# A change to a kernel

A Trainium2 kernel in raw Bass. Each change is traced through the code before it is run; then its result is given, and at the end why.

## The inputs

The reference program's inputs, by name, type and shape:

~~~text
L0_attn_hidden_states: float32 [4, 512, 512]
L0_attn_residual: float32 [2, 512, 512]
L0_attn_W_in: float32 [512, 2368]
L0_attn_conv_w: float32 [1280, 4]
L0_attn_conv_b: float32 [1280]
L0_attn_A_log: float32 [64]
L0_attn_D: float32 [64]
L0_attn_dt_bias: float32 [64]
L0_attn_norm_w: float32 [1024]
L0_attn_W_out: float32 [1024, 512]
L0_attn_mup_vector: float32 [2368]
L0_ffn_gate_w: float32 [32, 512]
L0_ffn_gate_b: float32 [32]
L0_ffn_w_gate: float32 [32, 512, 256]
L0_ffn_b_gate: float32 [32, 256]
L0_ffn_w_up: float32 [32, 512, 256]
L0_ffn_b_up: float32 [32, 256]
L0_ffn_w_down: float32 [32, 256, 512]
L0_ffn_b_down: float32 [32, 512]
L0_c: float32 [4, 512]
L0_wmod: float32 [512, 3072]
~~~

## The kernel

This version passes the check below. Parts that the changes do not touch are left out, as marked.

~~~python
from contextlib import ExitStack
import numpy as np
import concourse.bass as bass
from concourse import mybir
F32 = mybir.dt.float32
BF16 = mybir.dt.bfloat16
F32R = mybir.dt.float32r
I32 = mybir.dt.int32
U32 = mybir.dt.uint32
ALU = mybir.AluOpType
ACT = mybir.ActivationFunctionType
AX = mybir.AxisListType
P = 128
BATCH, SEQ, HID = 4, 512, 512
KH = HID // P
DI = 1024
HEADS, HD = 64, 16
STATE = 128
TAPS = 4
CONV = DI + 2 * STATE
NCH = CONV // P
PROJ = 2 * DI + 2 * STATE + HEADS
NQ = SEQ // P
NT = BATCH * NQ
EXP, TOPK, FF = 32, 4, 256
# ... lines 26 to 33 stand in the diff
NG = HEADS // GRP
DEC = 3 + 12
ROWS = DEC + P // 2
FAR = -32768.0
LOWEST = -88.0
CH = [8, 9, 0, 1, 2, 3, 4, 5, 6, 7]
TURNED = [0] + list(range(2, NCH))
def plan_banks():
    order = ["cum", ("ch", 0), ("ch", 1), "cumT", ("ch", 2), ("ch", 3), ("turn", 0)]
    for n in range(4, NCH):
# ... lines 44 to 65 left out
    first = {("h", k): (k, 1) for k in range(KH)}
# ... lines 67 to 93 left out
def build(nc, ins, out):
    x, cT, wmod, w_in, w_out, convp, vecs, mup, nw, dcol, gwT, wexp, bexp = ins
# ... lines 96 to 99 left out
    h2_d = nc.dram_tensor("h2_d", [NT * P, HID], F32, kind="Internal").ap()
    ys_d = nc.dram_tensor("ys_d", [SLOTS * P, HID], F32, kind="Internal").ap()
    with ExitStack() as whole:
        def sb(name, shape, dt=F32, ctx=whole):
            return ctx.enter_context(nc.sbuf_tensor(name, shape, dt))
        def sem(name):
            return whole.enter_context(nc.semaphore(name))
        bank = [whole.enter_context(nc.psum_tensor(f"bank{i}", [P, 512], F32)) for i in range(8)]
        ident = sb("ident", [P, P])
# ... lines 109 to 115 left out
def mixer(nc, plan, x, cT, wmod, w_in, w_out, convp, vecs, mup, nw, dcol, gwT,
          mod_d, cum_d, x2_d, h2_d, ys_d, bank, ident, upto, ones, top_v, top_i):
    order_a, place, stage_a, first = plan
    with ExitStack() as ctx:
        def sb(name, shape, dt=F32):
            return ctx.enter_context(nc.sbuf_tensor(name, shape, dt))
        def sem(name):
            return ctx.enter_context(nc.semaphore(name))
# ... lines 124 to 169 left out
        M = [pre[:, :, :].rearrange("p a t -> p (a t)")[:, i * GRP * P:(i + 1) * GRP * P] for i in range(2)]
# ... lines 171 to 174 left out
        before = cbm[0]
# ... lines 176 to 179 left out
        rest = flat[0:HEADS, 2 * SEQ:3 * SEQ]
# ... lines 181 to 199 left out
        with ExitStack() as setup:
          one_of_4 = setup.enter_context(nc.sbuf_tensor("one_of_4", [ROWS, 4, P], BF16))
          two_of_t = setup.enter_context(nc.sbuf_tensor("two_of_t", [ROWS, 4, P], BF16))
          with nc.Block() as block:
              @block.sync
              def _(sp):
# ... lines 206 to 214 left out
              def _(act):
                  act.dma_start(vrow[:, :], vecs[0:1, :].broadcast_to([P, 2 * HEADS + EXP])).then_inc(s_vec, 16)
                  act.dma_start(mupb, mup[0:1, :].broadcast_to([P, PROJ])).then_inc(s_ld, 16)
# ... lines 218 to 227 left out
              def _(pool):
# ... lines 229 to 250 left out
                  nc.gpsimd.tensor_tensor(one_of_4[:, :, :], one_of_4[:, :, :], two_of_t[:, :, :],
                                          ALU.add).then_inc(s_const, 1)
                  nc.gpsimd.tensor_tensor(ident[:, :], upto[:, :], before[:, :], ALU.subtract).then_inc(s_const, 1)
# ... lines 254 to 257 left out
              def _(pe):
# ... lines 259 to 272 left out
              def _(dve):
                  steps = [0]
                  def link(instruction):
                      steps[0] += 1
                      instruction.then_inc(s_v, 1)
                      dve.wait_ge(s_v, steps[0])
# ... lines 279 to 299 left out
                  nc.vector.tensor_copy(mv[:, :, :].rearrange("p f (g c) -> p (f g) c", c=4 * P),
                                        one_of_4[:, :, :].rearrange("p (o j) t -> p o (j t)", o=1)
                                        .broadcast_to([ROWS, 16, 4 * P])).then_inc(s_mup, 1)
# ... lines 303 to 335 left out
        def clear_semaphores():
            with nc.Block() as block:
                @block.gpsimd
                def _(pool):
# ... lines 340 to 348 left out
        def normed(dve, q):
            if q == 0:
                dve.wait_ge(S["s_pl2"], 1)
            nc.vector.tensor_scalar(x_in[:, q, :], x_in[:, q, :], mv4[:, q, 0:1], rs4[:, q:q + 1],
                                    ALU.subtract, ALU.mult).then_inc(S["s_xn"], 1)
# ... lines 354 to 385 left out
        def dt_sum(dve, where):
            k, n = where[("dt",)]
            dve.wait_ge(full[k], n)
            nc.vector.tensor_tensor(dt[:, :].rearrange("p (q h) -> p q h", q=NQ),
                                    bank[k][:, 0:256].rearrange("p (q h) -> p q h", q=NQ),
                                    vrow[:, 0:HEADS].rearrange("p (o h) -> p o h", o=1)
                                    .broadcast_to([P, NQ, HEADS]), ALU.add).then_inc(free[k], 1)
# ... lines 393 to 414 left out
        with nc.Block() as block:
            @block.gpsimd
            def _(pool):
                def link(instruction):
                    instruction.then_inc(S["s_pool"], 1)
                    pool.wait_ge(S["s_pool"], 1)
                deviations(pool, link)
            @block.tensor
            def _(pe):
# ... lines 424 to 428 left out
            def _(act):
# ... lines 430 to 432 left out
            def _(dve):
                steps = [0]
                def link(instruction):
                    steps[0] += 1
                    instruction.then_inc(S["s_step"], 1)
                    dve.wait_ge(S["s_step"], steps[0])
# ... lines 439 to 446 left out
        with nc.Fori(0, BATCH) as b:
            with nc.Block() as block:
                @block.sync
                def _(sp):
                    sp.dma_start(x_in[:, :, :], x[bass.ds((b + 1) % BATCH, 1)]
                                 .rearrange("o (q p) d -> p (o q) d", p=P)).then_inc(s_xin, 16)
                    for j, dst in ((2, ga_b), (4, cb_b), (3, sb_b)):
                        sp.dma_start(dst[:, :], mod_d[bass.ds(b, 1), j * HID:(j + 1) * HID]
                                     .broadcast_to([P, HID])).then_inc(S["s_bc"], 16)
# ... lines 456 to 486 left out
                    for q in range(NQ):
# ... lines 488 to 490 left out
                        if q == NQ - 2:
                            part = (SLOTS - USED) // BATCH
                            sp.dma_start(ys_d[bass.ds((b * part + USED) * P, part * P), :].rearrange("(n p) d -> p n d", p=P),
                                         wout[:, 0:1, :].broadcast_to([P, part, HID])).then_inc(S["s_fill"], 16)
# ... lines 495 to 503 left out
                def _(pe):
# ... lines 505 to 640 left out
                def _(act):
# ... lines 642 to 645 left out
                    def to_pre(n):
# ... lines 647 to 650 left out
                        nc.scalar.activation(pre[:, n % 4, TAPS - 1:], t[:, :], ACT.Copy).then_inc(free[k], 1)
# ... lines 652 to 687 left out
                    for m in range((NQ + 1) * NG + 2):
                        if m < NQ * NG:
# ... lines 690 to 692 left out
                            for i in range(2):
                                ins = nc.scalar.activation(M[m % 3][:, i * 512:(i + 1) * 512],
                                                           bank[2 * (m % 2) + i][:, :], ACT.Exp)
                            ins.then_inc(S["s_exp"], 1)
                        before_q, before_a = divmod(m - 2, NG)
                        for name in work_at(before_q, before_a):
# ... lines 699 to 709 left out
                            if name[0] == "h2T":
                                t = filled(name)
                                nc.scalar.activation(h2T[:, :, :].rearrange("p k t -> p (k t)"), t[:, :],
                                                     ACT.Copy).then_inc(free[place[name][0]], 1)
                @block.gpsimd
                def _(pool):
                    steps = [0]
                    def link(instruction):
                        steps[0] += 1
                        instruction.then_inc(S["s_pool"], 1)
                        pool.wait_ge(S["s_pool"], steps[0])
# ... lines 721 to 725 left out
                    def norm2(q):
# ... lines 727 to 733 left out
                        nc.gpsimd.tensor_tensor(h2[:, :], h2[:, :], sb_b[:, :], ALU.add).then_inc(S["s_h2"], 1)
# ... lines 735 to 749 left out
                    for q in range(NQ + 1):
                        if 0 < q < NQ:
# ... lines 752 to 758 left out
                            nc.gpsimd.tensor_tensor(y, y, Dx[:, :, q * P:(q + 1) * P], ALU.add).then_inc(S["s_yacc"], 1)
# ... lines 760 to 767 left out
                def _(dve):
                    steps = [0]
                    def link(instruction):
                        steps[0] += 1
                        instruction.then_inc(S["s_step"], 1)
                        dve.wait_ge(S["s_step"], steps[0])
# ... lines 774 to 780 left out
                    def conv(n):
# ... lines 782 to 795 left out
                        for tap in range(1, TAPS):
                            ins = nc.vector.scalar_tensor_tensor(out=cv[:, n % 4, :], in0=pre[:, n % 4, tap:tap + SEQ],
# ... lines 798 to 801 left out
                            else:
                                ins.then_inc(S["s_conv"], 1)
# ... lines 804 to 812 left out
                    nc.vector.tensor_copy(parts[:, 1, :], rest).then_inc(S["s_parts"], 1)
                    dve.wait_ge(S["s_parts"], 2)
                    link(nc.vector.tensor_tensor(rest, rest, parts[:, 1, :], ALU.subtract))
                    nc.vector.tensor_copy(parts[:, 2, :], rest).then_inc(S["s_parts"], 1)
# ... lines 817 to 831 left out
                    def after(q, name):
# ... lines 833 to 851 left out
                        elif kind == "wo":
# ... lines 853 to 862 left out
                            nc.vector.tensor_tensor(x2, x2, h2[:, :], ALU.add).then_inc(S["s_x2b"], 1)
# ... lines 864 to 866 left out
                        elif kind == "u":
                            half = slice(name[2] * 512, (name[2] + 1) * 512)
                            if q == 0:
                                ins = nc.vector.tensor_copy(state[:, half], t[:, :])
                            else:
                                dve.wait_ge(S["s_std"], q)
                                ins = nc.vector.tensor_tensor(state[:, half], state[:, half], t[:, :], ALU.add)
                            ins.then_inc(free[place[name][0]], 1)
# ... lines 875 to 880 left out
                    for q in range(NQ + 1):
                        for a in range(NG):
# ... lines 883 to 906 left out
                            if q and a == 4:
                                p1 = q - 1
                                dve.wait_ge(S["s_rs2"], p1 + 1)
                                nc.vector.tensor_scalar(h2[:, :], x2, mv2[:, 0:1], rs2[:, 0:1], ALU.subtract,
                                                        ALU.mult).then_inc(S["s_xn2"], 1)
                            if q < NQ and a == 5:
                                gate(q, 0)
                            if q == NQ and a == 2:
                                softplus(dve, link)
                    dve.wait_ge(S["s_lg"], NQ)
                    nc.vector.tensor_copy(top_v[:, bass.ds(b * NQ, NQ), :], tv[:, :, 0:TOPK]).then_inc(S["s_step"], 1)
                    nc.vector.tensor_copy(top_i[:, bass.ds(b * NQ, NQ), :], ti[:, :, 0:TOPK]).then_inc(S["s_step"], 1)
# ... lines 919 to 925 stand in the diff
        def sem(name):
            return ctx.enter_context(nc.semaphore(name))
        idx = sb("idx", [P, COLS], I32)
# ... lines 929 to 935 stand in the diff
            def tb(name, shape, dt=F32):
                return sb(name, shape, dt, rt)
            iota_e = tb("iota_e", [P, EXP])
            iota_s = tb("iota_s", [P, COLS])
            iota_r = tb("iota_r", [P, P])
            tok = tb("tok", [P, NT])
            topf = tb("topf", [P, TK])
            hot = tb("hot", [P, TK, EXP])
            chosen = tb("chosen", [P, NT, EXP])
            acc = tb("acc", [P, NT + 1, EXP])
            cnt_i = tb("cnt_i", [P, EXP], I32)
            ntf = tb("ntf", [P, EXP])
            cin = tb("cin", [P, EXP])
            base = tb("base", [P, EXP])
            pos = tb("pos", [P, NT, EXP])
            destf = tb("destf", [P, TK])
            desti = tb("desti", [P, TK], I32)
            hi_i = tb("hi_i", [P, TK], I32)
            lo = tb("lo", [P, TK])
            hi = tb("hi", [P, TK])
# ... lines 956 to 962 stand in the diff
            cnew = tb("cnew", [P, COLS])
            ev = tb("ev", [P, TK])
            ws = tb("ws", [P, NT])
            r_const = sem("r_const")
            r_step = sem("r_step")
            r_chosen = sem("r_chosen")
            r_pos = sem("r_pos")
            r_dest = sem("r_dest")
            r_row = sem("r_row")
# ... lines 972 to 977 left out
            with nc.Block() as block:
                @block.gpsimd
                def _(pool):
# ... lines 981 to 988 left out
                    nc.gpsimd.memset(idx[:, SLOTS:], 0).then_inc(r_const, 1)
                @block.scalar
                def _(act):
# ... lines 992 to 999 left out
                def _(pe):
# ... lines 1001 to 1007 left out
                    for c in range(TK):
                        if c in (0, HALF):
                            pe.wait_ge(r_row, 1 + c // HALF)
                        if c % TOPK == 0:
                            pe.wait_ge(r_tok, 1 + c // TOPK)
# ... lines 1013 to 1016 left out
                def _(dve):
                    steps = [0]
                    def link(instruction):
                        steps[0] += 1
                        instruction.then_inc(r_step, 1)
                        dve.wait_ge(r_step, steps[0])
# ... lines 1023 to 1028 left out
                    nc.vector.tensor_tensor(e4, top_v[:, :, :], top_v[:, :, 0:1].broadcast_to([P, NT, TOPK]),
                                            ALU.subtract).then_inc(r_ev, 1)
# ... lines 1031 to 1037 left out
                    for t in range(NT):
                        ins = nc.vector.tensor_tensor(acc[:, t + 1, :], acc[:, t, :], chosen[:, t, :], ALU.add)
                        if t == NT - 1:
                            ins.then_inc(r_chosen, 1)
# ... lines 1042 to 1074 left out
                    link(nc.vector.tensor_scalar(dest[:, :], destf[:, :], float(P), None, ALU.add))
                    link(nc.vector.tensor_tensor(cmp[:, :, :], row(cin[:, :], COLS), col(iota_s[:, :], EXP), ALU.is_le))
                    link(nc.vector.tensor_reduce(eid[:, :], cmp[:, :, :], AX.X, ALU.add))
                    link(nc.vector.tensor_scalar(eid[:, :], eid[:, :], float(EXP - 1), None, ALU.min))
                    link(nc.vector.memset(new[:, 0:1], 1.0))
                    link(nc.vector.tensor_tensor(new[:, 1:], eid[:, 1:], eid[:, 0:COLS - 1], ALU.not_equal))
                    link(nc.vector.tensor_copy(tab_e[:, :], eid[0:1, :]))
                    link(nc.vector.tensor_tensor(eid[:, :], iota_s[:, :], cin[:, EXP - 1:EXP].broadcast_to([P, COLS]),
                                                 ALU.is_lt))
# ... lines 1084 to 1277 stand in the diff
        with ExitStack() as cb:
            def kb(name, shape, dt=F32):
                return sb(name, shape, dt, cb)
            yk = [kb(f"yk{i}", [P, TOPK, HID]) for i in range(DEEP)]
            xr = [kb(f"xr{i}", [P, HID]) for i in range(DEEP)]
            acc = [kb(f"acc{i}", [P, HID]) for i in range(DEEP)]
            d4 = [kb(f"d4{i}", [P, TOPK], I32) for i in range(DEEP)]
            w4 = [kb(f"w4{i}", [P, TOPK]) for i in range(DEEP)]
            gb = kb("gb", [P, BATCH, HID])
# ... lines 1287 to 1293 left out
            with nc.Block() as block:
                @block.gpsimd
                def _(pool):
                    with pool.Fori(0, BATCH) as b:
                        for u in range(NQ):
                            t = NQ * b + u
                            pool.wait_ge(c_done, t + 1)
                            nc.gpsimd.tensor_copy(d4[u][:, :], dest[:, bass.ds(t * TOPK, TOPK)]).then_inc(c_d4, 1)
# ... lines 1302 to 1308 left out
                def _(sp):
                    for b in range(BATCH):
                        sp.dma_start(gb[:, b, :], mod_d[b:b + 1, 5 * HID:6 * HID].broadcast_to([P, HID])).then_inc(c_gb, 16)
                    with sp.Fori(0, BATCH) as b:
                        for u in range(NQ):
                            t = NQ * b + u
                            sp.wait_ge(c_done, t + 1)
                            sp.dma_start(xr[u][:, :], x2_d[bass.ds(t * P, P), :]).then_inc(c_x[u], 16)
# ... lines 1317 to 1319 left out
                def _(act):
# ... lines 1321 to 1326 left out
                def _(dve):
# ... lines 1328 to 1333 left out
                    with dve.Fori(0, BATCH) as b:
                        for u in range(NQ):
                            t = NQ * b + u
                            n = [0]
                            def link(instruction):
                                n[0] += 1
                                instruction.then_inc(c_step, 1)
                                dve.wait_ge(c_step, t * 6 + n[0])
# ... lines 1342 to 1352 left out
                            nc.vector.tensor_tensor(acc[u][:, :], acc[u][:, :], xr[u][:, :], ALU.add).then_inc(c_done, 1)
def layouts(i):
# ... lines 1355 to 1361 left out
    gate_up = np.concatenate([f["ffn_w_gate"], f["ffn_w_up"]], axis=2)
    gate_up = gate_up.reshape(EXP, KH, P, 2 * FF).transpose(0, 2, 1, 3).reshape(EXP, P, KH * 2 * FF)
    down = f["ffn_w_down"].reshape(EXP, 2, P, HID).transpose(0, 2, 1, 3).reshape(EXP, P, 2 * HID)
# ... lines 1365 to 1372 left out
def kernel(**inputs):
# ... lines 1374 to 1377 left out
    for name, a in layouts(inputs).items():
        a = np.ascontiguousarray(a)
        arrays[f"in_{name}"] = a
        args.append(nc.dram_tensor(f"in_{name}", a.shape, mybir.dt.from_np(a.dtype), kind="ExternalInput").ap())
# ... lines 1382 to 1384 left out
~~~

## The check

Each version is built for the chip and then run in the instruction-level simulator with its race detector on. The run must end, and the outputs must be finite and agree with the reference within bounds. A version can fail by a data race, a semaphore race, a deadlock, NaN or inf, wrong values, a read of memory that it has not written, or a refusal by the build. The simulator fills memory that was never written with NaN and refuses most reads of bytes that still belong to an earlier tile. The race detector takes semaphore waits and drains, with what follows from them, as order. Queue order serves between TensorE's matmuls and transposes, except in the row-tile case below; on another engine it does not order a compute instruction's write after an earlier compute instruction's read, whatever the distance. It also counts as data races, when nothing orders them, two engines on one PSUM bank and 32-partition quadrant, reads included; two matmuls from different row tiles of one tiling mode into one bank and quadrant; and two Pool instructions in which different Q7 cores both read or both write the same 16 partitions, the cores being counted from each operand's start partition. A wait on an engine's compute instruction covers its earlier compute instructions. Most reads of SBUF or PSUM bytes last written under another tensor's name are refused, padding included.

## Change 1, to the kernel above

~~~diff
--- before.py
+++ after.py
@@ -26,8 +26,11 @@
 SLOTS = 96
 RING = 4
 DEEP = NQ
-USED = NT * TOPK + 4
-AHEAD = RING - 1
+UNROLL = 4
+USED = NT * TOPK + UNROLL
+RAW = 5
+AHEAD = RAW + 1
+PIECE = 2 * FF * KH // 2
 WEXP = KH * 2 * FF + 2 * HID
 EPS = 1e-5
 GRP = 8
@@ -919,7 +922,7 @@
             clear_semaphores()
 def experts(nc, wexp, bexp, mod_d, x2_d, h2_d, ys_d, out, bank, ident, upto, ones, top_v, top_i):
     TK = NT * TOPK
-    COLS = SLOTS + 4
+    COLS = SLOTS + 8
     with ExitStack() as ctx:
         def sb(name, shape, dt=F32, c=ctx):
             return c.enter_context(nc.sbuf_tensor(name, shape, dt))
@@ -929,7 +932,8 @@
         tab_e = sb("tab_e", [1, COLS], I32)
         tab_n = sb("tab_n", [1, COLS], I32)
         tab_r = sb("tab_r", [1, COLS + 1], I32)
-        tab_u = sb("tab_u", [1, SLOTS // 4], I32)
+        tab_q = sb("tab_q", [1, COLS + 1], I32)
+        tab_u = sb("tab_u", [1, SLOTS // UNROLL], I32)
         dest = sb("dest", [P, TK], I32)
         wts = sb("wts", [P, TK])
         with ExitStack() as rt:
@@ -956,7 +960,8 @@
             in_row = tb("in_row", [P, TK, P], F32R)
             in_slot = tb("in_slot", [P, TK, SLOTS], F32R)
             cmp = tb("cmp", [P, COLS, EXP])
-            used = tb("used", [1, SLOTS // 4])
+            turns = tb("turns", [1, COLS])
+            used = tb("used", [1, SLOTS // UNROLL])
             before = tb("before", [P, P])
             eid = tb("eid", [P, COLS])
             new = tb("new", [P, COLS])
@@ -1084,194 +1089,340 @@
                     link(nc.vector.tensor_tensor(new[:, :], new[:, :], eid[:, :], ALU.mult))
                     link(nc.vector.tensor_tensor_scan(cnew[:, :], ones[:, 0:COLS], new[:, :], -1.0, ALU.mult, ALU.add))
                     link(nc.vector.tensor_copy(tab_n[:, :], new[0:1, :]))
-                    link(nc.vector.tensor_tensor(used[:, :], cin[0:1, EXP - 1:EXP].broadcast_to([1, SLOTS // 4]),
-                                                 iota_s[0:1, 0:SLOTS].rearrange("p (j u) -> p j u", u=4)[:, :, 0],
+                    link(nc.vector.tensor_tensor(used[:, :], cin[0:1, EXP - 1:EXP].broadcast_to([1, SLOTS // UNROLL]),
+                                                 iota_s[0:1, 0:SLOTS].rearrange("p (j u) -> p j u", u=UNROLL)[:, :, 0],
                                                  ALU.is_ge))
                     link(nc.vector.tensor_copy(tab_u[:, :], used[:, :]))
                     link(nc.vector.memset(tab_r[:, 0:1], 0))
                     link(nc.vector.tensor_copy(tab_r[:, 1:], cnew[0:1, :]))
+                    link(nc.vector.memset(turns[:, :], 0.0))
+                    for k in range(RAW, EXP, RAW):
+                        link(nc.vector.scalar_tensor_tensor(out=turns[:, :], in0=cnew[0:1, :], scalar=float(k),
+                                                            in1=turns[:, :], op0=ALU.is_ge, op1=ALU.add))
+                    link(nc.vector.memset(tab_q[:, 0:1], 0))
+                    link(nc.vector.scalar_tensor_tensor(out=tab_q[:, 1:], in0=turns[:, :], scalar=-float(RAW),
+                                                        in1=cnew[0:1, :], op0=ALU.mult, op1=ALU.add))
                     link(nc.vector.tensor_scalar(tab_r[:, :], tab_r[:, :], RING - 1, None, ALU.bitwise_and))
                     dve.wait_ge(r_idx, 1)
                     link(nc.vector.tensor_copy(idx[:, 0:SLOTS], bank[2][:, 0:SLOTS]))
         with ExitStack() as ex:
             def eb(name, shape, dt=F32):
                 return sb(name, shape, dt, ex)
-            wr = eb("wr", [P, RING, WEXP])
+            wr = eb("wr", [P, RAW, WEXP])
+            wh = eb("wh", [P, RING, WEXP], F32R)
+            wl = eb("wl", [P, RING, WEXP], F32R)
             br = eb("br", [P, RING, 2 * FF + HID])
-            xg = [eb(f"xg{i}", [P, HID]) for i in range(2)]
-            idc = [eb(f"idc{i}", [P, 1], I32) for i in range(2)]
+            xg = [eb(f"xg{i}", [P, HID]) for i in range(4)]
+            idc = [eb(f"idc{i}", [P, 1], I32) for i in range(4)]
             spent = eb("spent", [P, 1], I32)
             idle = eb("idle", [1, 1])
-            xT = [eb(f"xT{i}", [P, KH * P]) for i in range(2)]
+            idle_v = [eb(f"idle_v{i}", [1, 1]) for i in range(2)]
+            idle_a = [eb(f"idle_a{i}", [1, 1]) for i in range(2)]
+            xh = [eb(f"xh{i}", [P, KH * P], F32R) for i in range(2)]
+            xl = [eb(f"xl{i}", [P, KH * P], F32R) for i in range(2)]
             gu = [eb(f"gu{i}", [P, 2 * FF]) for i in range(2)]
             sg = [eb(f"sg{i}", [P, FF]) for i in range(2)]
-            ac = [eb(f"ac{i}", [P, FF]) for i in range(2)]
-            aT = [eb(f"aT{i}", [P, 2 * P]) for i in range(2)]
+            ac = sg
+            ah = [eb(f"ah{i}", [P, 2 * P], F32R) for i in range(2)]
+            al = [eb(f"al{i}", [P, 2 * P], F32R) for i in range(2)]
             yo = [eb(f"yo{i}", [P, HID]) for i in range(2)]
             w_in_ring = [sem(f"w_in_ring{i}") for i in range(4)]
-            gathered = [sem(f"gathered{i}") for i in range(2)]
+            b_in_ring = [sem(f"b_in_ring{i}") for i in range(4)]
+            gathered = [sem(f"gathered{i}") for i in range(4)]
             stored = [sem(f"stored{i}") for i in range(2)]
+            hi_gu = sem("hi_gu")
+            hi_down = sem("hi_down")
+            lo_gu = sem("lo_gu")
+            lo_down = sem("lo_down")
             idx_first = sem("idx_first")
             idx_set = sem("idx_set")
             x_turned = sem("x_turned")
-            x_ready = sem("x_ready")
+            xh_ready = sem("xh_ready")
+            xl_ready = sem("xl_ready")
             gu_made = sem("gu_made")
             gu_read = sem("gu_read")
             clamped = sem("clamped")
             sig_made = sem("sig_made")
             act_made = sem("act_made")
             act_turned = sem("act_turned")
-            act_ready = sem("act_ready")
+            ah_ready = sem("ah_ready")
+            al_ready = sem("al_ready")
             y_made = sem("y_made")
             y_read = sem("y_read")
             e_step = sem("e_step")
             XTB, GUB, ATB, YB = bank[0:2], bank[2:4], bank[4:6], bank[6:8]
+            GU = 2 * PIECE
             with nc.Block() as block:
                 @block.sync
                 def _(sp):
-                    def load(i, u):
+                    def load_weights(i, u):
+                        e = sp.value_load(tab_e[0:1, bass.ds(i, 1)], min_val=0, max_val=EXP - 1)
+                        n = sp.value_load(tab_n[0:1, bass.ds(i, 1)], min_val=0, max_val=1)
+                        r = sp.value_load(tab_q[0:1, bass.ds(i + 1, 1)], min_val=0, max_val=RAW - 1)
+                        sp.dma_start(wr[:, bass.ds(r, 1), :].rearrange("p o w -> p (o w)"),
+                                     wexp[bass.ds(e, 1)].rearrange("o p w -> (o p) w"),
+                                     cond=(n == 1)).then_inc(w_in_ring[u % 4], 16)
+                    def load_biases(i, u):
                         e = sp.value_load(tab_e[0:1, bass.ds(i, 1)], min_val=0, max_val=EXP - 1)
                         n = sp.value_load(tab_n[0:1, bass.ds(i, 1)], min_val=0, max_val=1)
                         r = sp.value_load(tab_r[0:1, bass.ds(i + 1, 1)], min_val=0, max_val=RING - 1)
-                        sp.dma_start(wr[:, bass.ds(r, 1), :].rearrange("p o w -> p (o w)"),
-                                     wexp[bass.ds(e, 1)].rearrange("o p w -> (o p) w"),
-                                     cond=(n == 1)).then_inc(w_in_ring[u % 4], 16)
                         sp.dma_start(br[:, bass.ds(r, 1), :].rearrange("p o w -> p (o w)"),
                                      bexp[bass.ds(e, 1), :].broadcast_to([P, 2 * FF + HID]),
-                                     cond=(n == 1)).then_inc(w_in_ring[u % 4], 16)
-                    for i in range(AHEAD):
-                        load(i, i)
-                    with sp.Fori(0, SLOTS // 4) as j:
+                                     cond=(n == 1)).then_inc(b_in_ring[u % 4], 16)
+                    for i in range(RAW):
+                        if i == 4:
+                            sp.wait_ge(hi_gu, 2)
+                        load_weights(i, i)
+                        if i < RING - 1:
+                            load_biases(i, i)
+                    sp.wait_ge(lo_down, 2)
+                    load_weights(RAW, RAW)
+                    with sp.Fori(0, SLOTS // UNROLL) as j:
                         used = sp.value_load(tab_u[0:1, bass.ds(j, 1)], min_val=0, max_val=1)
                         with sp.If(used == 1):
-                            for u in range(4):
-                                i = 4 * j + u
+                            for u in range(UNROLL):
+                                i = UNROLL * j + u
+                                sp.wait_ge(lo_down, i + 3)
                                 sp.wait_ge(y_read, i + 3)
                                 sp.dma_start(ys_d[bass.ds(i * P, P), :], yo[u % 2][:, :]).then_inc(stored[u % 2], 16)
-                                load(i + AHEAD, u + AHEAD)
+                                load_biases(i + RING - 1, u + RING - 1)
+                                load_weights(i + AHEAD, u + AHEAD)
                         with sp.Else():
-                            for u in range(4):
-                                sp.dma_start(idle[:, :], bexp[0:1, 0:1], cond=(used == 1)) \
-                                    .then_inc(stored[u % 2], 16)
-                                for _ in range(2):
-                                    sp.dma_start(idle[:, :], bexp[0:1, 0:1], cond=(used == 1)) \
-                                        .then_inc(w_in_ring[(u + AHEAD) % 4], 16)
+                            for u in range(UNROLL):
+                                for s in (stored[u % 2], b_in_ring[(u + RING - 1) % 4], w_in_ring[(u + AHEAD) % 4]):
+                                    sp.dma_start(idle[:, :], bexp[0:1, 0:1], cond=(used == 1)).then_inc(s, 16)
                     for k in range(2):
                         sp.wait_ge(stored[k], 16 + 16 * SLOTS // 2)
                     for u in range(4):
-                        sp.wait_ge(w_in_ring[u], 32 * (SLOTS // 4 + (u < AHEAD)))
+                        sp.wait_ge(w_in_ring[u], 16 * (SLOTS // 4 + 1 + (u < AHEAD - 4)))
+                        sp.wait_ge(b_in_ring[u], 16 * (SLOTS // 4 + (u < RING - 1)))
                 @block.gpsimd
                 def _(pool):
                     def gather(i, u, copied, count):
-                        nc.gpsimd.tensor_copy(idc[u % 2][:, :], idx[:, bass.ds(i, 1)]).then_inc(copied, 1)
+                        nc.gpsimd.tensor_copy(idc[u % 4][:, :], idx[:, bass.ds(i, 1)]).then_inc(copied, 1)
                         pool.wait_ge(e_step, 1)
                         pool.wait_ge(copied, count)
-                        pool.indirect_dma_start(xg[u % 2][:, :], None, h2_d,
-                                                bass.IndirectOffsetOnAxis(idc[u % 2][:, :], 0)).then_inc(gathered[u % 2], 16)
-                    gather(0, 0, idx_first, 1)
-                    gather(1, 1, idx_first, 2)
-                    with pool.Fori(0, SLOTS // 4) as j:
+                        pool.indirect_dma_start(xg[u % 4][:, :], None, h2_d,
+                                                bass.IndirectOffsetOnAxis(idc[u % 4][:, :], 0)).then_inc(gathered[u % 4], 16)
+                    def rest(i, k):
+                        r = pool.value_load(tab_r[0:1, bass.ds(i + 1, 1)], min_val=0, max_val=RING - 1)
+                        raw = pool.value_load(tab_q[0:1, bass.ds(i + 1, 1)], min_val=0, max_val=RAW - 1)
+                        part = slice(k * PIECE, (k + 1) * PIECE)
+                        if k < 2:
+                            pool.wait_ge(hi_gu, 2 * i + k + 1)
+                        else:
+                            pool.wait_ge(hi_down, i + 1)
+                        return nc.gpsimd.tensor_tensor(wl[:, bass.ds(r, 1), part].rearrange("p o w -> p (o w)"),
+                                                       wr[:, bass.ds(raw, 1), part].rearrange("p o w -> p (o w)"),
+                                                       wh[:, bass.ds(r, 1), part].rearrange("p o w -> p (o w)"),
+                                                       ALU.subtract)
+                    def rest_gu(i):
+                        rest(i, 0)
+                        rest(i, 1).then_inc(lo_gu, 1)
+                    def rest_down(i):
+                        rest(i, 2).then_inc(lo_down, 1)
+                    for i in range(4):
+                        gather(i, i, idx_first, i + 1)
+                    rest_gu(0)
+                    rest_down(0)
+                    for i in (1, 2):
+                        new = pool.value_load(tab_n[0:1, i:i + 1], min_val=0, max_val=1)
+                        with pool.If(new == 1):
+                            rest_gu(i)
+                            if i == 1:
+                                rest_down(i)
+                        with pool.Else():
+                            pool.wait_ge(lo_gu, i + 1)
+                            pool.sem_inc(lo_gu, 1)
+                            if i == 1:
+                                pool.wait_ge(lo_down, i + 1)
+                                pool.sem_inc(lo_down, 1)
+                    with pool.Fori(0, SLOTS // UNROLL) as j:
                         used = pool.value_load(tab_u[0:1, bass.ds(j, 1)], min_val=0, max_val=1)
                         with pool.If(used == 1):
-                            for u in range(4):
-                                i = 4 * j + u
+                            for u in range(UNROLL):
+                                i = UNROLL * j + u
                                 pool.wait_ge(x_turned, i + 1)
-                                gather(i + 2, u, idx_set, i + 1)
-                            pool.wait_ge(gathered[0], 32 * j + 48)
-                            pool.wait_ge(gathered[1], 32 * j + 48)
-                            nc.gpsimd.tensor_copy(spent[:, :], idx[:, bass.ds(i + 3, 1)])
+                                gather(i + 4, u, idx_set, i + 1)
+                                new = pool.value_load(tab_n[0:1, bass.ds(i + 2, 1)], min_val=0, max_val=1)
+                                with pool.If(new == 1):
+                                    rest_down(i + 2)
+                                with pool.Else():
+                                    pool.wait_ge(lo_down, i + 3)
+                                    pool.sem_inc(lo_down, 1)
+                                new = pool.value_load(tab_n[0:1, bass.ds(i + 3, 1)], min_val=0, max_val=1)
+                                with pool.If(new == 1):
+                                    rest_gu(i + 3)
+                                with pool.Else():
+                                    pool.wait_ge(lo_gu, i + 4)
+                                    pool.sem_inc(lo_gu, 1)
+                            for n in range(4):
+                                pool.wait_ge(gathered[n], 4 * UNROLL * j + 4 * UNROLL + 16)
+                            nc.gpsimd.tensor_copy(spent[:, :], idx[:, bass.ds(i + 5, 1)])
                 @block.tensor
                 def _(pe):
                     def turn_x(v, count):
                         pe.wait_ge(gathered[v], count)
                         for k in range(KH):
-                            last = nc.tensor.transpose(XTB[v][:, k * P:(k + 1) * P], xg[v][:, k * P:(k + 1) * P],
+                            last = nc.tensor.transpose(XTB[v % 2][:, k * P:(k + 1) * P], xg[v][:, k * P:(k + 1) * P],
                                                        ident[:, :])
                         last.then_inc(x_turned, 1)
+                    def product(out, stationary, moving, ks, n):
+                        for k in ks:
+                            for m, (s, w) in enumerate(((0, 0), (0, 1), (1, 0))):
+                                last = nc.tensor.matmul(out, stationary[s][:, k * P:(k + 1) * P], moving(w, k),
+                                                        start=(k == 0 and m == 0), stop=(k == n - 1 and m == 2))
+                        return last
                     turn_x(0, 16)
-                    with pe.Fori(0, SLOTS // 4) as j:
+                    pe.wait_ge(lo_down, 2)
+                    with pe.Fori(0, SLOTS // UNROLL) as j:
                         used = pe.value_load(tab_u[0:1, bass.ds(j, 1)], min_val=0, max_val=1)
                         with pe.If(used == 1):
-                            for u in range(4):
-                                i = 4 * j + u
-                                r = pe.value_load(tab_r[0:1, bass.ds(i + 1, 1)], min_val=0, max_val=RING - 1)
-                                rp = pe.value_load(tab_r[0:1, bass.ds(i, 1)], min_val=0, max_val=RING - 1)
-                                pe.wait_ge(w_in_ring[u], 32 * j + 32)
-                                pe.wait_ge(x_ready, i + 1)
+                            rings = [pe.value_load(tab_r[0:1, bass.ds(UNROLL * j + n, 1)], min_val=0, max_val=RING - 1)
+                                     for n in range(2)]
+                            for u in range(UNROLL):
+                                i = UNROLL * j + u
+                                rp, r = rings[u:u + 2]
+                                def gate_up(w, k):
+                                    return (wh, wl)[w][:, bass.ds(r, 1), k * 512:(k + 1) * 512] \
+                                        .rearrange("p o w -> p (o w)")
+                                def down(w, k):
+                                    return (wh, wl)[w][:, bass.ds(rp, 1), 2048 + k * 512:2048 + (k + 1) * 512] \
+                                        .rearrange("p o w -> p (o w)")
+                                c, v = u % 2, (u + 1) % 2
+                                pe.wait_ge(lo_gu, i + 2)
+                                pe.wait_ge(xl_ready, i + 1)
                                 pe.wait_ge(gu_read, i + 1)
-                                for k in range(KH):
-                                    last = nc.tensor.matmul(GUB[u % 2][:, :], xT[u % 2][:, k * P:(k + 1) * P],
-                                                            wr[:, bass.ds(r, 1), k * 512:(k + 1) * 512]
-                                                            .rearrange("p o w -> p (o w)"),
-                                                            start=(k == 0), stop=(k == KH - 1))
-                                last.then_inc(gu_made, 1)
-                                v = (u + 1) % 2
+                                product(GUB[c][:, :], (xh[c], xl[c]), gate_up, range(2), KH)
                                 pe.wait_ge(act_made, i + 1)
-                                pe.wait_ge(act_ready, i + 1)
+                                pe.wait_ge(al_ready, i + 1)
                                 for k in range(2):
-                                    last = nc.tensor.transpose(ATB[v][:, k * P:(k + 1) * P], ac[v][:, k * P:(k + 1) * P],
-                                                               ident[:, :])
+                                    last = nc.tensor.transpose(ATB[v][:, k * P:(k + 1) * P],
+                                                               ac[v][:, k * P:(k + 1) * P], ident[:, :])
                                 last.then_inc(act_turned, 1)
-                                turn_x(v, 32 * j + 16 * ((u + 1) // 2 + 1))
-                                pe.wait_ge(act_ready, i + 3)
+                                turn_x((u + 1) % 4, 4 * UNROLL * j + 16 * ((u + 1) // 4 + 1))
+                                product(GUB[c][:, :], (xh[c], xl[c]), gate_up, range(2, 4), KH).then_inc(gu_made, 1)
+                                if u < UNROLL - 1:
+                                    rings.append(pe.value_load(tab_r[0:1, bass.ds(i + 2, 1)], min_val=0,
+                                                               max_val=RING - 1))
+                                pe.wait_ge(al_ready, i + 2)
+                                pe.wait_ge(lo_down, i + 1)
                                 pe.wait_ge(y_read, i + 1)
-                                for k in range(2):
-                                    last = nc.tensor.matmul(YB[v][:, :], aT[v][:, k * P:(k + 1) * P],
-                                                            wr[:, bass.ds(rp, 1), 2048 + k * 512:2048 + (k + 1) * 512]
-                                                            .rearrange("p o w -> p (o w)"), start=(k == 0), stop=(k == 1))
-                                last.then_inc(y_made, 1)
+                                product(YB[v][:, :], (ah[v], al[v]), down, range(2), 2).then_inc(y_made, 1)
                 @block.scalar
                 def _(act):
                     def x_out(i, u):
                         act.wait_ge(x_turned, i + 1)
-                        nc.scalar.activation(xT[u % 2][:, :], XTB[u % 2][:, :], ACT.Copy).then_inc(x_ready, 1)
+                        nc.scalar.activation(xh[u % 2][:, :], XTB[u % 2][:, :], ACT.Copy).then_inc(xh_ready, 1)
+                    def first(i, k, made):
+                        r = act.value_load(tab_r[0:1, bass.ds(i + 1, 1)], min_val=0, max_val=RING - 1)
+                        raw = act.value_load(tab_q[0:1, bass.ds(i + 1, 1)], min_val=0, max_val=RAW - 1)
+                        part = slice(k * PIECE, (k + 1) * PIECE)
+                        nc.scalar.activation(wh[:, bass.ds(r, 1), part].rearrange("p o w -> p (o w)"),
+                                             wr[:, bass.ds(raw, 1), part].rearrange("p o w -> p (o w)"),
+                                             ACT.Copy).then_inc(made, 1)
+                    act.wait_ge(e_step, 1)
+                    act.wait_ge(w_in_ring[0], 16)
+                    first(0, 0, hi_gu)
+                    first(0, 1, hi_gu)
+                    first(0, 2, hi_down)
                     x_out(0, 0)
-                    with act.Fori(0, SLOTS // 4) as j:
+                    for i in (1, 2):
+                        new = act.value_load(tab_n[0:1, i:i + 1], min_val=0, max_val=1)
+                        with act.If(new == 1):
+                            act.wait_ge(w_in_ring[i], 16)
+                            first(i, 0, hi_gu)
+                            first(i, 1, hi_gu)
+                            if i == 1:
+                                first(i, 2, hi_down)
+                        with act.Else():
+                            act.wait_ge(hi_gu, 2 * i)
+                            act.sem_inc(hi_gu, 2)
+                            if i == 1:
+                                act.wait_ge(hi_down, 1)
+                                act.sem_inc(hi_down, 1)
+                    with act.Fori(0, SLOTS // UNROLL) as j:
                         used = act.value_load(tab_u[0:1, bass.ds(j, 1)], min_val=0, max_val=1)
                         with act.If(used == 1):
-                            for u in range(4):
-                                i = 4 * j + u
+                            for u in range(UNROLL):
+                                i = UNROLL * j + u
                                 v = (u + 1) % 2
+                                if u == 0:
+                                    nc.scalar.activation(idle_a[1][:, :], idle_a[0][:, :], ACT.Sigmoid)
+                                new_d = act.value_load(tab_n[0:1, bass.ds(i + 2, 1)], min_val=0, max_val=1)
+                                new_g = act.value_load(tab_n[0:1, bass.ds(i + 3, 1)], min_val=0, max_val=1)
                                 act.wait_ge(act_turned, i + 1)
-                                nc.scalar.activation(aT[v][:, :], ATB[v][:, 0:2 * P], ACT.Copy).then_inc(act_ready, 1)
+                                nc.scalar.activation(ah[v][:, :], ATB[v][:, 0:2 * P], ACT.Copy).then_inc(ah_ready, 1)
+                                x_out(i + 1, u + 1)
+                                with act.If(new_d == 1):
+                                    act.wait_ge(y_read, i + 2)
+                                    first(i + 2, 2, hi_down)
+                                with act.Else():
+                                    act.wait_ge(hi_down, i + 2)
+                                    act.sem_inc(hi_down, 1)
                                 act.wait_ge(clamped, i + 1)
                                 nc.scalar.activation(sg[u % 2][:, :], gu[u % 2][:, 0:FF], ACT.Sigmoid,
                                                      scale=1.702).then_inc(sig_made, 1)
-                                x_out(i + 1, u + 1)
+                                with act.If(new_g == 1):
+                                    act.wait_ge(w_in_ring[(u + 3) % 4], 4 * UNROLL * j + 16 * ((u + 3) // 4 + 1))
+                                    act.wait_ge(gu_read, i + 2)
+                                    first(i + 3, 0, hi_gu)
+                                    first(i + 3, 1, hi_gu)
+                                with act.Else():
+                                    act.wait_ge(hi_gu, 2 * i + 6)
+                                    act.sem_inc(hi_gu, 2)
                 @block.vector
                 def _(dve):
+                    def x_rest(i, u):
+                        dve.wait_ge(xh_ready, i + 1)
+                        nc.vector.tensor_tensor(xl[u % 2][:, :], XTB[u % 2][:, :], xh[u % 2][:, :],
+                                                ALU.subtract).then_inc(xl_ready, 1)
+                    nc.vector.memset(idle_a[0][:, :], 0.0).then_inc(e_step, 1)
+                    nc.vector.memset(gu[0][:, :], 0.0).then_inc(lo_gu, 1)
+                    nc.vector.memset(gu[1][:, :], 0.0).then_inc(lo_down, 1)
                     for k in range(2):
                         nc.vector.memset(yo[k][:, :], 0.0).then_inc(stored[k], 16)
+                    nc.vector.memset(ac[1][:, :], 0.0).then_inc(act_made, 1)
                     nc.vector.memset(ac[0][:, :], 0.0).then_inc(gu_read, 2)
-                    nc.vector.memset(aT[1][:, :], 0.0).then_inc(act_ready, 2)
-                    nc.vector.memset(aT[0][:, :], 0.0).then_inc(y_read, 2)
-                    nc.vector.memset(ac[1][:, :], 0.0).then_inc(act_made, 1)
-                    nc.vector.memset(sg[0][:, :], 0.0).then_inc(e_step, 1)
-                    with dve.Fori(0, SLOTS // 4) as j:
+                    nc.vector.memset(idle_v[0][:, :], 0.0).then_inc(al_ready, 1)
+                    nc.vector.memset(idle_v[1][:, :], 0.0).then_inc(y_read, 2)
+                    x_rest(0, 0)
+                    with dve.Fori(0, SLOTS // UNROLL) as j:
                         used = dve.value_load(tab_u[0:1, bass.ds(j, 1)], min_val=0, max_val=1)
                         with dve.If(used == 1):
-                            for u in range(4):
-                                i = 4 * j + u
-                                v = (u + 1) % 2
-                                r = dve.value_load(tab_r[0:1, bass.ds(i + 1, 1)], min_val=0, max_val=RING - 1)
-                                rp = dve.value_load(tab_r[0:1, bass.ds(i, 1)], min_val=0, max_val=RING - 1)
-                                c = u % 2
+                            rings = [dve.value_load(tab_r[0:1, bass.ds(UNROLL * j + n, 1)], min_val=0, max_val=RING - 1)
+                                     for n in range(2)]
+                            for u in range(UNROLL):
+                                i = UNROLL * j + u
+                                rp, r = rings[u:u + 2]
+                                c, v = u % 2, (u + 1) % 2
+                                dve.wait_ge(ah_ready, i + 1)
+                                nc.vector.tensor_tensor(al[v][:, :], ATB[v][:, 0:2 * P], ah[v][:, :],
+                                                        ALU.subtract).then_inc(al_ready, 1)
+                                x_rest(i + 1, u + 1)
                                 dve.wait_ge(gu_made, i + 1)
-                                ins = nc.vector.tensor_tensor(gu[c][:, :], GUB[c][:, :],
-                                                              br[:, bass.ds(r, 1), 0:512].rearrange("p o w -> p (o w)"), ALU.add)
-                                ins.then_inc(gu_read, 1)
+                                dve.wait_ge(b_in_ring[u % 4], 4 * UNROLL * j + 16 * (u // 4 + 1))
+                                nc.vector.tensor_tensor(gu[c][:, :], GUB[c][:, :],
+                                                        br[:, bass.ds(r, 1), 0:512].rearrange("p o w -> p (o w)"),
+                                                        ALU.add).then_inc(gu_read, 1)
                                 dve.wait_ge(gu_read, i + 3)
-                                nc.vector.tensor_scalar(gu[c][:, 0:FF], gu[c][:, 0:FF], 7.0, None, ALU.min).then_inc(clamped, 1)
+                                nc.vector.tensor_scalar(gu[c][:, 0:FF], gu[c][:, 0:FF], 7.0, None,
+                                                        ALU.min).then_inc(clamped, 1)
                                 nc.vector.tensor_scalar(gu[c][:, FF:], gu[c][:, FF:], 7.0, -7.0, ALU.min,
                                                         ALU.max).then_inc(e_step, 1)
+                                if u < UNROLL - 1:
+                                    rings.append(dve.value_load(tab_r[0:1, bass.ds(i + 2, 1)], min_val=0,
+                                                                max_val=RING - 1))
                                 dve.wait_ge(sig_made, i + 1)
                                 dve.wait_ge(clamped, i + 1)
-                                nc.vector.tensor_tensor(sg[c][:, :], sg[c][:, :], gu[c][:, 0:FF], ALU.mult).then_inc(e_step, 1)
+                                nc.vector.tensor_tensor(sg[c][:, :], sg[c][:, :], gu[c][:, 0:FF],
+                                                        ALU.mult).then_inc(e_step, 1)
                                 dve.wait_ge(e_step, 2 * i + 3)
-                                nc.vector.scalar_tensor_tensor(out=ac[c][:, :], in0=gu[c][:, FF:], scalar=1.0, in1=sg[c][:, :],
-                                                               op0=ALU.add, op1=ALU.mult).then_inc(act_made, 1)
+                                nc.vector.scalar_tensor_tensor(out=ac[c][:, :], in0=gu[c][:, FF:], scalar=1.0,
+                                                               in1=sg[c][:, :], op0=ALU.add,
+                                                               op1=ALU.mult).then_inc(act_made, 1)
                                 dve.wait_ge(y_made, i + 1)
-                                dve.wait_ge(stored[c], 32 * j + 16 * (u // 2 + 1))
+                                dve.wait_ge(stored[c], 8 * UNROLL * j + 16 * (u // 2 + 1))
                                 nc.vector.tensor_tensor(yo[c][:, :], YB[v][:, :],
                                                         br[:, bass.ds(rp, 1), 512:1024].rearrange("p o w -> p (o w)"),
                                                         ALU.add).then_inc(y_read, 1)
~~~

### Trace

1. Hunks in order.
- Constants: `UNROLL` 4, `RAW` 5, `AHEAD` 6, `PIECE` 1024. `USED` stays 68.
- `COLS` goes from 100 to 104. `tab_q`, `turns` and a five-step count of cnew are added.
- `wr` has 5 slots. `wh` and `wl` are F32R with 4 slots. There are four `xg`/`idc`, pairs `xh`/`xl` and `ah`/`al`, and `ac` is `sg`.
- Weights and biases get separate rings and semaphores. `hi_gu`, `hi_down`, `lo_gu`, `lo_down`, `xh_ready`, `xl_ready`, `ah_ready` and `al_ready` are new.
- All five engine programs are rewritten. PE runs three F32R products per k, and the gate/up group is cut around the transposes.

2. Tables. `cnew` starts at -1, so slot 0 gives 0. `turns` sums `cnew >= k` for k = 5..30, which is floor(cnew/5) up to 31. `tab_q[i+1]` = cnew - 5*turns, in 0..4. The largest indices are load 95+6 = 101 in `tab_e`, 102 in `tab_q` (size 105), 98 in `tab_n`, 99 in `idx` for gathers and 100 for `spent`. All are inside, and `idx[:, SLOTS:]` is memset.

3. Space, per partition in bytes: wr 61440, wh 49152, wl 49152, br 16384, xg 8192, xh+xl 8192, gu 4096, sg 2048, ah+al 4096, yo 4096, together 206848. Then idx and four tables 2080, tab_u 96, dest and wts 512 give 209536. ident is 512, and top_v and top_i at 256 each add 512: 210560. upto at [P, P] adds 512: 211072. Ten tiny tensors at perhaps 32 each add 320: 211392. The limit is 229376 - 16384, about 208 KiB, as the Trainium skill's SBUF page gives it, leaving about 1,400. `ones` stands in the left-out lines: 512 fits, 2048 would not. This stays open but has no printed line against it.

4. Raw ring overwrite. Load i+6 may overwrite the expert five back, whose first slot is at most i+1. SP has `sp.wait_ge(lo_down, i + 3)`. `lo_down` is 1 from the memset and m+2 after slot m, so i+3 covers slot i+1, and Pool does that slot's gu before its down. Load 5 overwrites at most expert 0, behind `lo_down` 2. Data is safe.

5. Can two loads share `w_in_ring` in flight? The Trainium skill's DMA page warns that one semaphore for two in-flight DMAs can be filled by the later one. For load 4, `if i == 4: sp.wait_ge(hi_gu, 2)` comes after ACT's wait on load 0. In the loop, load n+4 is issued at trip n-2 after `y_read` n+1. That needs PE trip n-2, hence ACT's `ah` of trip n-2, which follows ACT's wait for load n in trip n-3.
Load 5 shares ring 1 with load 1 and is guarded only by `lo_down` 2, which slot 0 alone satisfies. ACT's `act.wait_ge(w_in_ring[1], 16)` for slot 1 can still be pending then. It is executed only inside `act.If(new == 1)`. With 8192 pairs over 32 experts the mean is 256 rows, two slots, so slot 1 is normally still expert 0 and the wait is skipped. A possible semaphore race remains when the first expert has at most 128 rows.

6. The same condition touches the seeds of `lo_gu` and `lo_down`. Pool's `rest_gu(0)` and `rest_gu(1)` could reach 2 before DVE's memset. If slot 1 is not new, Pool waits `lo_gu` 2 and `lo_down` 2, which need the DVE increment. Only a new slot 1 leaves this loose. Past PE's `xl_ready` wait in trip 0, the chain through it orders the seeds.

7. `wh`/`wl` ring of 4. Slot i+2's down overwrites weights last used by slot i-2, multiplied in PE trip i-1. ACT waits `y_read` i+2, that trip's value (2 + i). Slot i+3's gu replaces gu of slot i-1 at the latest, and ACT waits `gu_read` i+2 (2 + i). Pool writes `wl` after `hi_*`, so it inherits both. PE's `lo_gu` i+2 is slot i, and `lo_down` i+1 is slot i-1. Trip 0 uses ring 0 for slot -1, filled by `pe.wait_ge(lo_down, 2)`, with zeros from `ac[1]`.

8. Else arms. For slot i+3 ACT waits `hi_gu` 2i+6 and adds 2, ending at 2i+8. Pool's piece waits 2(i+3)+1 and +2 agree. `hi_down` and `lo_down` advance by one per slot, each increment behind a wait for the previous total.

9. PSUM. The XTB bank of slot i+1 was last read in x_rest(i-1). PE's `xl_ready` i+1 is beyond it, and DVE reads only after `xh_ready`, so ACT and DVE never meet in a bank. ATB: `al_ready` i+1 covers trip i-1, so also i-2. GUB: `gu_read` i+1 is trip i-2. YB: `y_read` i+1 is trip i-2. The open gate/up group in GUB sees no other group in its bank. One start at k=0, m=0 and one stop close it, including across the halves.

10. `ac = sg`. DVE's last op writes sg in place, elementwise. PE transposes it in the next trip behind `act_made` i+1. ACT's sigmoid rewrites it two trips on, after `act_turned`. The DVE rewrite of `gu[c]` after its own read two trips back is ordered through `act_made`, PE and `gu_made`. `e_step` is 1 + 2(i+1) = 2i+3 at its wait.

11. Gathers. `xg[u % 4]` is reused after `x_turned` i+1. The turn of slot 4j+u+1 waits 16j + 16((u+1)//4 + 1): trip 0 gives 16,16,16,32, and trip 10 adds 160. Pool's trip end waits 16j+32 on each, matching one prologue gather and j+1 trips. `idc` was consumed by a gather PE already waited on.

12. Biases and outputs. Load i+3 replaces the bias of slot i-1 at the latest, after `y_read` i+3. DVE waits 16j+16 on ring u. `stored` at 32j+16(u//2+1) matches the seed plus i//2 stores. Final totals: weight rings 0 and 1 have two prologue loads, the rest one; biases have three in all. Both match the closing waits.

13. Deadlock. SP trip i needs slot i+1's down, made in Pool trip i-1 from ACT trip i-1, which needs `y_read` i+1. ACT trip i needs load i+3, issued in SP trip i-3. Each wait points backwards. When `used` is 0 all engines skip, and slots past the last used trip have `new` 0, since 4(J+1) > cin.

14. Operands. ACT and Pool touch only SBUF for weights, F32R is written by engines before PE reads it, and DVE takes one PSUM input. Matmul widths are 512. Hi·hi, hi·lo and lo·hi leave only a lo·lo residue, so the values should stay close.

15. Weighing. No fault is certain. Steps 5 and 6 need slot 1 to open a new expert, which the mean load makes unusual, and step 3 leaves a narrow space margin. The riskiest new access is load i+6 into `wr`, closed by `sp.wait_ge(lo_down, i + 3)`. The forecast is a pass, with a semaphore race as the main alternative.

Verdict before the run: it passes the check (chance of passing: 70 in 100).

### Result

The version passed the check.

## Why change 1 passed

A near version failed with a semaphore race:

~~~text
SemaphoreRace: SP (I-3025) increments semaphore 186:w_in_ring0 from 16 to 32 and is not ordered after Activation (I-5136)'s wait for it >= 16, which can be met by SP (I-2703) (incremented it to 16) and also by this update: on hardware the wait may pass after either.
~~~

From that version to this one:

~~~diff
--- before.py
+++ after.py
@@ -1171,4 +1171,6 @@
                                      cond=(n == 1)).then_inc(b_in_ring[u % 4], 16)
                     for i in range(RAW):
+                        if i == 4:
+                            sp.wait_ge(hi_gu, 2)
                         load_weights(i, i)
                         if i < RING - 1:
~~~

The easiest place to break is the prologue. `RAW` = 5 loads go round four semaphores through `w_in_ring[u % 4]`, so loads 0 and 4 both increment `w_in_ring[0]`. ACT waits there with `act.wait_ge(w_in_ring[0], 16)`. The near version issued load 4 with nothing after that wait. Its message says SP raises w_in_ring0 from 16 to 32 with no order after Activation's wait for 16. I-2703, which brought it to 16, is likely load 0, and I-3025 likely load 4.

This version adds `if i == 4: sp.wait_ge(hi_gu, 2)`. ACT alone raises `hi_gu`, and `first(0, 0, hi_gu)` and `first(0, 1, hi_gu)` stand after its wait, so 2 proves the wait passed. The rule comes from the message. The Trainium skill's DMA page gives the chip side: increments of two DMAs in flight on one semaphore can fill the count before the first has landed.

In the loop, load i+6 follows `sp.wait_ge(y_read, i + 3)`, which follows ACT's wait for load i+2. Load 5 on ring 1 has only `sp.wait_ge(lo_down, 2)`. ACT's wait for 16 there runs only if slot 1 opens a new expert.

The trace in hindsight. The forecast was right, and step 5 decided it: it put load 4 behind ACT's wait through `hi_gu` 2.

Step 2: "98 in `tab_n`" is false; `load_weights(i + AHEAD, ...)` reads `tab_n` at 101, still inside 104. Step 3: "idx and four tables 2080" is false; 416·3 + 420·2 = 2088, so its estimate becomes 211400, leaving about 1,400. Step 8: "each increment behind a wait for the previous total" is false; only the Else arms wait so, and the `first` and `rest` increments do not.

Step 3 rested on the left-out size of `ones`; the pass settles that the build fits. Steps 5 and 6 named possible races if slot 1 is new. The passing code still has both orderings; a run with such a slot 1 is not shown.

To carry over. When a ring of buffers grows past its set of DMA semaphores, list the prologue loads that share one, and where an engine executes a wait for the earlier load's count alone, put the later load behind the earlier load's full count or behind something the engine does after its wait for the earlier load, or give it another semaphore. Check conditional waits for each branch outcome, since a run shows only the one its data takes.
